# A change to a kernel

A Trainium2 kernel in raw Bass. Each change is traced through the code before it is run; then its result is given, and at the end why.

## The inputs

The reference program's inputs, by name, type and shape:

~~~text
x: float32 [8, 512, 256]
ctx_1024: float32 [8, 1601, 256]
L0_attn_past_kv: float32 [16, 16, 16]
L0_attn_W_qkv: float32 [256, 768]
L0_attn_gn_weight: float32 [16]
L0_attn_gn_bias: float32 [16]
L0_xattn_Wq: float32 [256, 256]
L0_xattn_bq: float32 [256]
L0_xattn_Wk: float32 [256, 256]
L0_xattn_bk: float32 [256]
L0_xattn_Wv: float32 [256, 256]
L0_xattn_bv: float32 [256]
L0_xattn_Wo: float32 [256, 256]
L0_xattn_bo: float32 [256]
L0_ffn_gate_w: float32 [8, 256]
L0_ffn_lb_bias: float32 [8]
L0_ffn_expert_gate_w: float32 [8, 128, 256]
L0_ffn_expert_up_w: float32 [8, 128, 256]
L0_ffn_expert_down_w: float32 [8, 256, 128]
L0_ffn_shared_gate_w: float32 [256, 256]
L0_ffn_shared_up_w: float32 [256, 256]
L0_ffn_shared_down_w: float32 [256, 256]
~~~

## The kernel

This version passes the check below. Parts that the changes do not touch are left out, as marked.

~~~python
from contextlib import ExitStack
import numpy as np
import concourse.bass as bass
from concourse import mybir
F32 = mybir.dt.float32
BF16 = mybir.dt.bfloat16
F32R = mybir.dt.float32r
ALU = mybir.AluOpType
ACT = mybir.ActivationFunctionType
AX = mybir.AxisListType
P = 128
B, T, D, H = 8, 512, 256, 16
HD = D // H
TT = T // P
KT = D // P
HT = P // HD
NT = B * TT
S = 1601
SC = -(-S // P)
EPS = 1e-5
def widths(total, step):
    return [min(step, total - i) for i in range(0, total, step)]
R_BANKS = 6
SPLIT_PASSES = ((1, 0), (0, 1), (0, 0))
Y_BANKS = (7, 6)
R_ITEMS = 36
R_LINKS = 19
def retention(nc, x_all, ln2, io):
    with ExitStack() as ctx:
        def sb(name, shape, dt=F32):
            return ctx.enter_context(nc.sbuf_tensor(name, shape, dt))
        def sem(name):
            return ctx.enter_context(nc.semaphore(name))
        ps = ctx.enter_context(nc.psum_tensor("r_ps", [P, 8, 512], F32))
# ... lines 35 to 85 left out
        NCONST = 10
        block = ctx.enter_context(nc.Block())
        @block.sync
        def _(sp):
            sp.dma_start(x_all[:, 0:TT, :], io["x"][0].rearrange("(n p) d -> p n d", p=P)).then_inc(x_loaded, 16)
            sp.dma_start(ident[:], io["ident"]).then_inc(ident_loaded, 16)
            sp.dma_start(wqkv[:], io["wqkv"].rearrange("(k p) n -> p k n", p=P)).then_inc(rw_loaded, 16)
            for t, name in ((kscale, "kscale"), (qdecay, "qdecay"), (headmask, "headmask"),
                            (blockmask, "blockmask"), (chunkdecay, "chunkdecay"), (meanw, "meanw"),
                            (decay, "decay"), (past, "past"), (gw, "gw"), (gb, "gb")):
                sp.dma_start(t[:], io[name]).then_inc(consts, 16)
            for b in range(1, B):
                sp.wait_ge(x_loaded, 16 * b)
                sp.dma_start(x_all[:, b * TT:(b + 1) * TT, :],
                             io["x"][b].rearrange("(n p) d -> p n d", p=P)).then_inc(x_loaded, 16)
        @block.tensor
        def _(pe):
            def v_of(c, f):
                return vz[:, c, f * HT // 2:(f + 1) * HT // 2, 0:4:3, :]
            def turn_y(b):
                pe.wait_ge(y_ready, (b + 1) * KT)
                if not (isinstance(b, int) and b == 0):
                    pe.wait_ge(x1_ready, b * 2)
                for half in range(2):
                    for t in range(2):
                        for f in range(KT):
                            m = pe.transpose(ps[:, Y_BANKS[half], t * D + f * P:t * D + (f + 1) * P],
                                             y[:, f, (2 * half + t) * P:(2 * half + t + 1) * P], ident[:])
                    m.then_inc(y_filled, 1)
            def stats(b):
                pe.wait_ge(stats_ready, b + 1)
                pe.matmul(ps[:, R_BANKS, 0:2], meanw[:], rs2[:], start=True, stop=True).then_inc(stats_filled, 1)
            def turn_rows(b, bank):
                pe.wait_ge(xn_ready, b + 1)
                for f in range(KT):
                    o = bank()
                    for t in range(TT):
                        m = pe.transpose(ps[:, o, t * P:(t + 1) * P], xn[:, t, f * P:(f + 1) * P], ident[:])
                    m.then_inc(filled, 1)
            def product(out_, lhs, rhs):
                for n, (l, r) in enumerate(SPLIT_PASSES):
                    for kk in range(KT):
                        m = pe.matmul(out_, lhs(l, kk), rhs(r, kk), start=n == 0 and kk == 0,
                                      stop=n == len(SPLIT_PASSES) - 1 and kk == KT - 1)
                return m
            def batch(b, last=False):
# ... lines 132 to 134 left out
                def bank():
                    if not (first and KT + k[0] < R_BANKS):
                        pe.wait_ge(drained, start + (k[0] - R_BANKS + 1))
                    k[0] += 1
                    return (KT + k[0] - 1) % R_BANKS
                pe.wait_ge(drained, start if first else start - 1)
                for part in range(2):
                    if part and not first:
# ... lines 143 to 156 left out
                def scores(c):
                    for f in range(KT):
                        if c == 0:
                            pe.wait_ge(q_wide, b * KT * HT + (f + 1) * HT)
                        for half in range(2):
                            o = bank()
                            pe.matmul(ps[:, o, :], kT[:, f, c * P:(c + 1) * P],
                                      qwide[:, f, 4 * half:4 * half + 4, c * P:(c + 1) * P],
                                      start=True, stop=True).then_inc(filled, 1)
                def states(c):
                    for f in range(KT):
                        o = bank()
                        pe.matmul(ps[:, o, 0:P], kd[:, c, f * P:(f + 1) * P],
                                  v_of(c, f), start=True, stop=True).then_inc(filled, 1)
                def output(c):
# ... lines 172 to 181 left out
                    for f in range(KT):
                        for odd in range(2):
                            for pair in range(HT // 2):
                                h = f * HT + 2 * pair + odd
                                m = pe.matmul(ps[32 * pair:32 * (pair + 1), o, f * P:(f + 1) * P],
                                              vz[:, c, h // 2, 2 * odd:2 * odd + 2, :].rearrange("p x d -> p (x d)"),
                                              probs[:, c % 2, h, :], start=False,
                                              stop=f == KT - 1 and odd == 1 and pair == HT // 2 - 1,
                                              tile_position=(0, 32 * pair), skip_group_check=True)
                    m.then_inc(filled, 1)
                probs_item = [12, 18, 25, 32]
# ... lines 193 to 218 left out
            def root(n):
                act.wait_ge(var_ready, n)
                nc.scalar.activation(std[:], var[:], ACT.Sqrt).then_inc(std_ready, 1)
            def widen(b, f):
                act.wait_ge(drained, KT + b * R_ITEMS + (f + 1))
                for h in range(HT):
                    ins = nc.scalar.activation(qwide[:, f, h, :], qT[:, f, :], ACT.Copy, scale=headmask[:, h:h + 1])
                    ins.then_inc(q_wide, 1)
# ... lines 227 to 251 left out
            def decay_q(b):
                pool.wait_ge(drained, KT + b * R_ITEMS + KT)
                qd = qdecay[:].unsqueeze(2).broadcast_to([P, KT, TT, P])
                nc.gpsimd.tensor_tensor(qg[:].rearrange("p k (c t) -> p k c t", c=TT),
                                        qT[:].rearrange("p k (c t) -> p k c t", c=TT), qd,
                                        ALU.mult).then_inc(q_decayed, 1)
            def group_norm(b):
                pool.wait_ge(affine_ready, b + 1)
                nc.gpsimd.tensor_tensor(pool_carrier[:], ga[:], gbm[:], ALU.add)
                for f in range(KT):
                    nc.gpsimd.tensor_scalar(y[:, f, :], rT[:, f, :], ga[:, f:f + 1], gbm[:, f:f + 1],
                                            ALU.mult, ALU.add).then_inc(y_ready, 1)
# ... lines 264 to 269 left out
        def _(dve):
            steps = [0]
            base = [0]
            def link(ins):
                steps[0] += 1
                ins.then_inc(link_r, 1)
                dve.wait_ge(link_r, base[0] + steps[0])
            def carry_wait():
                nc.vector.memset(carrier[:], 0.0)
            def row_moments(b):
                for t in range(TT):
                    ins = nc.vector.bn_stats(bst[:, t, :], x_all[:, bass.ds(b * TT + t, 1), :].rearrange("p o d -> p (o d)"))
                link(ins)
                carry_wait()
                for t in range(TT):
                    ins = nc.vector.bn_aggr(lmv[:, t, :], bst[:, t, :])
                link(ins)
                nc.vector.tensor_scalar(var[:], lmv[:, :, 1], EPS, None, ALU.add).then_inc(var_ready, 1)
            def normalise_moments(b):
                dve.wait_ge(x_loaded, b * 16 + 16)
                row_moments(b)
            def normalise(b, n):
                dve.wait_ge(std_ready, n)
                link(nc.vector.reciprocal(rstd[:], std[:]))
                for t in range(TT):
                    ins = nc.vector.tensor_scalar(xn[:, t, :], x_all[:, bass.ds(b * TT + t, 1), :].rearrange("p o d -> p (o d)"),
                                                  lmv[:, t, 0:1], rstd[:, t:t + 1], ALU.subtract, ALU.mult)
                ins.then_inc(xn_ready, 1)
            def second_moments(b):
                for half in range(2):
                    dve.wait_ge(y_filled, b * 2 + (half + 1))
                    xb = x_all[:, bass.ds(b * TT + 2 * half, 2), :]
                    nc.vector.tensor_tensor(xb, xb, ps[:, Y_BANKS[half], :].rearrange("p (t d) -> p t d", t=2),
                                            ALU.add).then_inc(x1_ready, 1)
                dve.wait_ge(x1_ready, b * 2 + 2)
                carry_wait()
                row_moments(b)
            def keep_second(b, n):
                out = ln2[:, bass.ts(b, TT), :]
                nc.vector.tensor_copy(out[:, :, 0], lmv[:, :, 0])
                dve.wait_ge(std_ready, n)
                link(nc.vector.reciprocal(out[:, :, 1], std[:]))
            def batch_moments(items):
                dve.wait_ge(drained, items)
                carry_wait()
                link(nc.vector.bn_aggr(rmv[:], rbst[:]))
                nc.vector.tensor_copy(rs2[:, 0:1], rmv[:, 0:1])
                nc.vector.scalar_tensor_tensor(out=rs2[:, 1:2], in0=rmv[:, 0:1], scalar=rmv[:, 0:1],
                                               in1=rmv[:, 1:2], op0=ALU.mult, op1=ALU.add).then_inc(stats_ready, 1)
            def batch_variance(b):
                dve.wait_ge(stats_filled, b + 1)
                link(nc.vector.tensor_copy(gs2[:], ps[:, R_BANKS, 0:2]))
                link(nc.vector.tensor_scalar(rmv[:, 0:1], gs2[:, 0:1], gs2[:, 0:1], None, ALU.mult))
                link(nc.vector.tensor_scalar(rmv[:, 1:2], gs2[:, 1:2], rmv[:, 0:1], EPS, ALU.subtract, ALU.add))
                nc.vector.tensor_copy(var[:], rmv[:, 1:2].broadcast_to([P, TT])).then_inc(var_ready, 1)
            def batch_affine(n):
                dve.wait_ge(std_ready, n)
                link(nc.vector.reciprocal(rstd[:], std[:]))
                link(nc.vector.tensor_scalar(ga[:], gw[:], rstd[:, 0:1], None, ALU.mult))
                link(nc.vector.tensor_scalar(gbm[:], ga[:], gs2[:, 0:1], None, ALU.mult))
                nc.vector.tensor_tensor(gbm[:], gb[:], gbm[:], ALU.subtract).then_inc(affine_ready, 1)
            def keep_xnT(f, o):
                link(nc.vector.tensor_copy(xnT[0][:, f, :], ps[:, o, :]))
                nc.vector.tensor_tensor(xnT[1][:, f, :], ps[:, o, :], xnT[0][:, f, :],
                                        ALU.subtract).then_inc(drained, 1)
            def batch(b, roots, first=False, last=False):
                k = [0]
                start = KT + b * R_ITEMS
                def item():
                    dve.wait_ge(filled, start + (k[0] + 1))
                    k[0] += 1
                    return (KT + k[0] - 1) % R_BANKS
# ... lines 342 to 355 left out
                def scores(c):
                    for f in range(KT):
                        for half in range(2):
                            h = f * HT + half * 4
                            nc.vector.tensor_tensor(probs[:, c % 2, h:h + 4, :],
                                                    ps[:, item(), :].rearrange("p (h t) -> p h t", h=4),
                                                    decay[:, h:h + 4, :], ALU.mult).then_inc(drained, 1)
                def states(c):
                    for f in range(KT):
                        o = item()
                        if c == 0:
                            nc.vector.tensor_tensor(state[:, 1, f, :], ps[:, o, 0:P], blockmask[:],
                                                    ALU.mult).then_inc(drained, 1)
                        else:
                            link(nc.vector.tensor_tensor(stmp[:], ps[:, o, 0:P], blockmask[:], ALU.mult))
                            nc.vector.scalar_tensor_tensor(out=state[:, c + 1, f, :], in0=state[:, c, f, :],
                                                           scalar=chunkdecay[:, f:f + 1], in1=stmp[:],
                                                           op0=ALU.mult, op1=ALU.add).then_inc(drained, 1)
                            dve.wait_ge(drained, start + k[0])
                def output(c):
                    o = item()
                    nc.vector.tensor_copy(rT[:, :, c * P:(c + 1) * P],
                                          ps[:, o, 0:D].rearrange("p (f t) -> p f t", f=KT))
                    nc.vector.bn_stats(rbst[:, c, :], ps[:, o, 0:D]).then_inc(drained, 1)
# ... lines 380 to 392 left out
                if not last:
                    normalise(b + 1, roots + (1 if first else 3))
                scores(3)
                states(2)
# ... lines 397 to 430 left out
G = 4
GH = H // G
KPARTS = [1, 0, 0]
QPARTS = [0, 1, 0]
NB = len(KPARTS)
XR = NB * HD
MR = 2
ROWS = 64
PAIRS = GH // 2
FULL = S // 512
TAIL_AT = FULL * 512 - 1
TAIL = S - TAIL_AT
W_BANKS = 3
COLS = [(i * 512, w) for i, w in enumerate(widths(S, 512))]
V_RUNS = [(0, 2), (2, 2), (4, 2), (6, 2), (8, 2), (10, 1), (11, 1), (12, 1)]
SPLITS = KT + KT * len(COLS)
AHEAD = 4
SHIFT_CHUNK = SC - 3
K_CHUNKS = (2, 4, 6, 8)
V_CHUNKS = ((1, 9), (1, 11), (2, 9), (2, 11), (3, 2), (3, 4), (3, 6), (3, 8))
BY_ACT = ("xnT", "q", "k", "v", "shift", "oT")
def maxima_items(g):
    out = []
    for pair in range(PAIRS):
        out += [("max", g, pair, half, t, i) for t in range(TT) for i in range(FULL) for half in range(2)]
        out += [("tails", g, pair, half) for half in range(2)]
    return out
def projection_items():
    q = [("xnT", f) for f in range(KT)] + [("q", f) for f in range(KT)]
    k = [[("k", f, i) for i in range(len(COLS))] for f in range(KT)]
    v = [("v", i) for i in range(len(V_RUNS))]
    return q, k, v
def work_of(prev, following):
# ... lines 464 to 478 left out
        for (g, c), item in zip(V_CHUNKS, v):
# ... lines 480 to 486 left out
    for g in range(G):
        if g < G - 1 or following:
# ... lines 489 to 491 left out
            for c in range(SC - AHEAD):
                n = 2 * -(-len(todo) // (2 * (SC - AHEAD - c)))
                front[g][c] += todo[0:2]
                mid[g][c] += todo[2:n]
# ... lines 496 to 504 left out
def order(plan):
    return [item for group in plan for chunk in group for part in chunk for item in part]
def prologue_items():
    q, k, v = projection_items()
    return q + k[0] + v + k[1] + maxima_items(0) + [("shift", 0)]
def drains(items, by_act):
    return sum((item[0] in BY_ACT) == by_act for item in items)
PLANS = {"first": work_of(False, True), "mid": work_of(True, True), "last": work_of(True, False)}
PROLOGUE = prologue_items()
N_PRO, N_FIRST, N_MID = len(PROLOGUE), len(order(PLANS["first"])), len(order(PLANS["mid"]))
X_LINKS = 14
S_ITEMS = 2 * SC * G
def cross_attention(nc, x_all, ln2, io):
    assert N_MID % W_BANKS == 0
    with ExitStack() as ctx:
        def sb(name, shape, dt=F32):
            return ctx.enter_context(nc.sbuf_tensor(name, shape, dt))
        def sem(name):
            return ctx.enter_context(nc.semaphore(name))
        ps = ctx.enter_context(nc.psum_tensor("x_ps", [P, 8, 512], F32))
        PV, WORK = 4, 5
# ... lines 526 to 550 left out
        k_dram = nc.dram_tensor("k_parts", [B, KT, 2, P, S], F32, kind="Internal").ap()
        q_dram = nc.dram_tensor("q_parts", [B, KT, 2, P, T], F32, kind="Internal").ap()
# ... lines 553 to 562 left out
        NCONST = 9
        NSET = 2 * G + 3
        MLOADS = 16 * GH
        KQ = 16 * 2 * NB * 2
        def at_start(b, counted):
            pro, first, mid = (counted(items) for items in (PROLOGUE, order(PLANS["first"]), order(PLANS["mid"])))
            return pro if isinstance(b, int) and b == 0 else b * mid + (pro + first - mid)
        def drained(b, by_act):
            return at_start(b, lambda items: drains(items, by_act))
        def after(b, kind, item):
            items = order(PLANS[kind])
            by_act = item[0] in BY_ACT
            return drained(b, by_act) + drains(items[:items.index(item) + 1], by_act)
        def after0(item):
            return drains(PROLOGUE[:PROLOGUE.index(item) + 1], item[0] in BY_ACT)
        def bank_of(b, n):
            return WORK + ((N_PRO if isinstance(b, int) and b == 0 else N_PRO + N_FIRST) + n) % W_BANKS
        def split(engine, ops, dst, b1, n, count, w):
            engine.wait_ge(drained_a, count)
            whole = rest[:, n % 2, 0:w]
            ops.tensor_tensor(dst(0), whole, zero[:].broadcast_to([P, w]), ALU.add).then_inc(split_step, 1)
            engine.wait_ge(split_step, b1 * SPLITS + (n + 1))
            ops.tensor_tensor(dst(1), whole, dst(0), ALU.subtract).then_inc(split_done, 1)
            engine.wait_ge(split_done, b1 * SPLITS + (n + 1))
        def split_q(engine, ops, b1, f, count):
            if not (isinstance(b1, int) and b1 == 0):
                engine.wait_ge(q_spilled, b1 * 16)
            split(engine, ops, lambda j: qp[:, f, j, :], b1, f, count, T)
        def split_k(engine, ops, b1, f, i, count):
            c, w = COLS[i]
            if f:
                engine.wait_ge(k_spilled[0], b1 * 16 + 16)
            elif not (isinstance(b1, int) and b1 == 0):
                engine.wait_ge(k_spilled[1], b1 * 16)
            split(engine, ops, lambda j: kp[:, j, c:c + w], b1, KT + f * len(COLS) + i, count, w)
        block = ctx.enter_context(nc.Block())
        @block.sync
        def _(sp):
            for t, name in ((ident, "ident"), (bq, "bq"), (bk, "bk"), (bv, "bv"), (bo, "bo")):
                sp.dma_start(t[:], io[name]).then_inc(consts, 16)
            for t, name in ((wq, "wq"), (wk, "wk"), (wv, "wv"), (wo, "wo")):
                sp.dma_start(t[:], io[name].rearrange("(k p) n -> p k n", p=P)).then_inc(consts, 16)
            def load_ctx(b):
                sp.dma_start(ctxT[:], io["ctxT"][b].rearrange("(k p) c -> p k c", p=P)).then_inc(ctx_loaded, 16)
            def spill_q(b):
                sp.wait_ge(split_done, b * SPLITS + KT)
                sp.dma_start(q_dram[b].rearrange("k j p t -> p (k j) t"),
                             qp[:].bitcast(F32).rearrange("p k j t -> p (k j) t")).then_inc(q_spilled, 16)
            def spill_k(b, f):
                sp.wait_ge(split_done, b * SPLITS + KT + (f + 1) * len(COLS))
                sp.dma_start(k_dram[b, f].rearrange("j p t -> p j t"), kp[:].bitcast(F32)).then_inc(k_spilled[f], 16)
            def load_group(b, g):
                f, lo = g // 2, (g % 2) * GH * HD
                if lo == 0:
                    sp.wait_ge(k_spilled[f], b * 16 + 16)
                    if f == 0:
                        sp.wait_ge(q_spilled, b * 16 + 16)
                for dst, src, parts in ((qst[g], q_dram, QPARTS), (kst[g], k_dram, KPARTS)):
                    for half in range(2):
                        for n, part in enumerate(parts):
                            at = half * ROWS + n * HD
                            rows = src[b, f, part, lo:lo + GH * HD, :].rearrange("(j h d) c -> h d j c", h=2, d=HD)
                            sp.dma_start(dst[at:at + HD, :, :].bitcast(F32), rows[half]).then_inc(kq_loaded[g], 16)
            def attended(b, g):
                sp.wait_ge(s_filled, b * S_ITEMS + (g + 1) * 2 * SC)
            def load_shift(g, done):
                sp.wait_ge(drained_a, done)
                for j in range(GH):
                    at = (j % 2) * ROWS + XR
                    sp.dma_start(qst[g][at:at + MR, j // 2, :].bitcast(F32),
                                 mrows[j * MR:(j + 1) * MR, :].bitcast(F32)).then_inc(m_loaded, 16)
            load_ctx(0)
            sp.wait_ge(ones_set, NSET)
            spill_q(0)
            for f in range(KT):
                spill_k(0, f)
                load_group(0, 2 * f)
                load_group(0, 2 * f + 1)
            load_shift(0, drains(PROLOGUE, True))
            def batch(b, kind):
                if kind != "last":
                    sp.wait_ge(drained_a, drained(b, True))
                    load_ctx(b + 1)
                if kind != "first":
                    attended(b - 1, G - 1)
                    load_group(b, G - 1)
                for g in range(G):
                    if kind != "last" and g > 1:
                        attended(b, g - 1)
                        load_group(b + 1, g - 1)
                    if g < G - 1 or kind != "last":
                        load_shift((g + 1) % G, after(b, kind, ("shift", (g + 1) % G)))
                    if kind != "last":
                        if g == 1:
                            spill_q(b + 1)
                            spill_k(b + 1, 0)
                            load_group(b + 1, 0)
                        if g == 2:
                            spill_k(b + 1, 1)
            batch(0, "first")
            with sp.Fori(1, B - 1) as b:
                batch(b, "mid")
            batch(B - 1, "last")
        @block.tensor
        def _(pe):
            pe.wait_ge(consts, 16 * NCONST)
            pe.wait_ge(ones_set, NSET)
            def tail(o, g, pair, half, t):
                rows = slice(half * ROWS, half * ROWS + XR)
                return pe.matmul(o[:, t * TAIL:(t + 1) * TAIL], qst[g][rows, pair, t * P:(t + 1) * P],
                                 kst[g][rows, pair, TAIL_AT:S], start=True, stop=True)
            def work(item, bank, b1, ready):
                o = ps[:, bank, :]
                kind = item[0]
                if kind == "xnT":
                    pe.wait_ge(xn_ready, b1 + 1)
                    for t in range(TT):
                        m = pe.transpose(o[:, t * P:(t + 1) * P], xn[:, t, item[1] * P:(item[1] + 1) * P], ident[:])
                elif kind == "q":
                    pe.wait_ge(drained_a, ready(("xnT", 1)))
                    for kk in range(KT):
                        m = pe.matmul(o, wq[:, kk, item[1] * P:(item[1] + 1) * P], xnT[:, kk, :],
                                      start=kk == 0, stop=kk == KT - 1)
                elif kind == "k":
                    pe.wait_ge(ctx_loaded, b1 * 16 + 16)
                    c, w = COLS[item[2]]
                    for kk in range(KT):
                        m = pe.matmul(o[:, 0:w], wk[:, kk, item[1] * P:(item[1] + 1) * P], ctxT[:, kk, c:c + w],
                                      start=kk == 0, stop=kk == KT - 1)
                elif kind == "v":
                    c0, n = V_RUNS[item[1]]
                    for c in range(c0, c0 + n):
                        w = min(P, S - c * P)
                        for kk in range(KT):
                            m = pe.matmul(o[0:w, (c - c0) * D:(c - c0 + 1) * D], ctxT[:, kk, c * P:c * P + w],
                                          wv[:, kk, :], start=kk == 0, stop=kk == KT - 1)
                elif kind == "max":
                    _, g, pair, half, t, i = item
                    rows = slice(half * ROWS, half * ROWS + XR)
                    m = pe.matmul(o, qst[g][rows, pair, t * P:(t + 1) * P], kst[g][rows, pair, i * 512:(i + 1) * 512],
                                  start=True, stop=True)
                elif kind == "tails":
                    _, g, pair, half = item
                    if half == 0:
                        return
                    before = ps[:, WORK + (bank - WORK - 1) % W_BANKS, :]
                    for t in range(TT):
                        m0 = tail(before, g, pair, 0, t)
                        m = tail(o, g, pair, 1, t)
                    m0.then_inc(filled, 1)
                elif kind == "shift":
                    for t in range(TT):
                        m = pe.matmul(o[0:GH * MR, t * P:(t + 1) * P], mparts[:, t, :, :], identr[:],
                                      start=True, stop=True)
                elif kind == "norm":
                    for t in range(TT):
                        m = pe.transpose(o[:, t * P:(t + 1) * P], ou[:, t * P:(t + 1) * P], ident[:])
                elif kind == "oT":
                    pe.wait_ge(drained_v, ready(("norm", G - 1)))
                    for t in range(TT):
                        m = pe.transpose(o[:, t * P:(t + 1) * P], o_all[:, t, item[1] * P:(item[1] + 1) * P],
                                         ident[:])
                elif kind == "wo":
                    pe.wait_ge(drained_a, ready(("oT", 1)))
                    for n in range(2):
                        t = 2 * item[1] + n
                        for kk in range(KT):
                            m = pe.matmul(o[:, n * D:(n + 1) * D], oT[:, kk, t * P:(t + 1) * P], wo[:, kk, :],
                                          start=kk == 0, stop=kk == KT - 1)
                m.then_inc(filled, 1)
            def wait_bank(before, n, v, a):
                by_act = before[n][0] in BY_ACT
                pe.wait_ge(drained_a if by_act else drained_v, (a if by_act else v) + drains(before[:n + 1], by_act))
            for n, item in enumerate(PROLOGUE):
                if n >= W_BANKS:
                    wait_bank(PROLOGUE, n - W_BANKS, 0, 0)
                if item == ("max", 0, 0, 0, 0, 0):
                    pe.wait_ge(kq_loaded[0], KQ)
                if item == ("shift", 0):
                    pe.wait_ge(negm_ready, 1)
                work(item, WORK + n % W_BANKS, 0, after0)
            def batch(b, kind):
                previous = {"first": PROLOGUE, "mid": order(PLANS["mid"]), "last": order(PLANS["mid"])}[kind][-W_BANKS:]
                before = previous + order(PLANS[kind])
                base_v, base_a = (drained(b, a) - drains(previous, a) for a in (False, True))
                k = [0]
                def values(g, q):
                    if q == 0:
                        if not (kind == "first" and g == 0):
                            pe.wait_ge(pv_evac, b * G + g)
                        pe.wait_ge(v_ready, b * 2 * G + 2 * (g + 1))
                    pe.wait_ge(exp_done, b * S_ITEMS + (g * 2 * SC + 2 * (q + 1)))
                    w = min(P, S - q * P)
                    for j in range(GH):
                        slot = (g * 2 * SC + 2 * q + j // 2) % 4
                        m = pe.matmul(ps[32 * j:32 * j + HD + 1, PV, :], vst[g][0:w, q, j, :],
                                      probs[0:w, slot, j % 2, :], start=q == 0, stop=q == SC - 1)
                    m.then_inc(pv_used, 1)
                def fill(g, items):
                    for item in items:
                        if item[0] == "max" and item[2:] == (0, 0, 0, 0):
                            pe.wait_ge(kq_loaded[item[1]], (b + (item[1] <= g)) * KQ + KQ)
                        if item[0] == "shift":
                            pe.wait_ge(negm_ready, b * G + (g + 2))
                        if item[0] == "norm":
                            pe.wait_ge(pv_evac, b * G + g)
                        wait_bank(before, k[0], base_v, base_a)
                        work(item, bank_of(b, k[0]), b + 1, lambda i: after(b, kind, i))
                        k[0] += 1
                for g in range(G):
                    pe.wait_ge(m_loaded, b * MLOADS * G + MLOADS * (g + 1))
                    for c in range(SC):
                        w = min(P, S - c * P)
                        for pair in range(2):
                            n = g * 2 * SC + 2 * c + pair
                            if not (kind == "first" and n < 2):
                                pe.wait_ge(exp_done, b * S_ITEMS + (n - 1))
                            for h in range(2):
                                rows = slice(h * ROWS, h * ROWS + XR + MR)
                                m = pe.matmul(ps[0:w, 2 * (n % 2) + h, :], kst[g][rows, pair, c * P:c * P + w],
                                              qst[g][rows, pair, :], start=True, stop=True)
                            m.then_inc(s_filled, 1)
                            fill(g, PLANS[kind][g][c][pair])
                        if c:
                            values(g, c - 1)
                    values(g, SC - 1)
            batch(0, "first")
            with pe.Fori(1, B - 1) as b:
                batch(b, "mid")
            batch(B - 1, "last")
            last = order(PLANS["last"])
            end = last + [("norm", G - 1), ("oT", 0), ("oT", 1), ("wo", 0), ("wo", 1)]
            base_v, base_a = (drained(B - 1, a) for a in (False, True))
            def ready(item):
                by_act = item[0] in BY_ACT
                return (base_a if by_act else base_v) + drains(end[:end.index(item, len(last)) + 1], by_act)
            pe.wait_ge(pv_evac, B * G)
            for n in range(len(last), len(end)):
                wait_bank(end, n - W_BANKS, base_v, base_a)
                work(end[n], bank_of(B - 1, n), B, ready)
        @block.scalar
        def _(act):
            def work(item, bank, b, b1, kind, count, shifts):
                o = ps[:, bank, :]
                later = not (isinstance(b1, int) and b1 == 0)
                if item[0] == "q":
                    keep_whole(o, bq[:, item[1]:item[1] + 1], item[1], b1, T, count)
                elif item[0] == "k":
                    _, f, i = item
                    keep_whole(o, bk[:, f:f + 1], KT + f * len(COLS) + i, b1, COLS[i][1], count)
                elif item[0] == "v":
                    c0, n = V_RUNS[item[1]]
                    w = min(P, S - c0 * P)
                    if c0 == 0 and later:
                        act.wait_ge(v_ready, b1 * 2 * G)
                    act.wait_ge(filled, count)
                    nc.scalar.activation(v_all[0:w, c0:c0 + n, :], o[0:w, 0:n * D].rearrange("p (c d) -> p c d", c=n),
                                         ACT.Copy).then_inc(drained_a, 1)
                elif item[0] == "xnT":
                    if kind == "mid":
                        act.wait_ge(drained_v, after(b, kind, ("wo", 1)))
                    act.wait_ge(filled, count)
                    nc.scalar.activation(xnT[:, item[1], :], o, ACT.Copy).then_inc(drained_a, 1)
                elif item[0] == "oT":
                    act.wait_ge(filled, count)
                    nc.scalar.activation(oT[:, item[1], :], o, ACT.Copy).then_inc(drained_a, 1)
                elif item[0] == "shift":
                    if not (isinstance(shifts, int) and shifts == 0):
                        act.wait_ge(m_loaded, shifts * MLOADS)
                    act.wait_ge(filled, count)
                    nc.scalar.activation(mrows[:], o[0:GH * MR, :], ACT.Copy).then_inc(drained_a, 1)
            def keep_whole(o, bias, n, b1, w, count):
                if not (isinstance(b1, int) and b1 == 0 and n < 2):
                    act.wait_ge(split_done, b1 * SPLITS + (n - 1))
                act.wait_ge(filled, count)
                nc.scalar.activation(rest[:, n % 2, 0:w], o[:, 0:w], ACT.Identity, bias=bias).then_inc(drained_a, 1)
            def evacuate(groups):
                act.wait_ge(pv_used, groups)
                nc.scalar.activation(ou[:], ps[:, PV, :], ACT.Copy).then_inc(pv_evac, 1)
            act.wait_ge(consts, 16 * NCONST)
            for n, item in enumerate(PROLOGUE):
                if item[0] in BY_ACT:
                    work(item, WORK + n % W_BANKS, 0, 0, "prologue", n + 1, 0)
            def batch(b, kind):
                start = at_start(b, len)
                k = 0
                for g in range(G):
                    for c in range(SC):
                        w = min(P, S - c * P)
                        for pair in range(2):
                            n = g * 2 * SC + 2 * c + pair
                            act.wait_ge(s_filled, b * S_ITEMS + (n + 1))
                            if not (kind == "first" and n // 2 < 2):
                                act.wait_ge(pv_used, b * (S_ITEMS // 2) + (n // 2 - 1))
                            nc.scalar.activation(probs[0:w, n % 4, :, :], ps[0:w, 2 * (n % 2):2 * (n % 2) + 2, :],
                                                 ACT.Exp, scale=HD ** -0.5).then_inc(exp_done, 1)
                            if c == 0 and pair == 0 and not (kind == "first" and g == 0):
                                if g == 0:
                                    tail = order(PLANS["mid"])
                                    tail = tail[tail.index(("norm", G - 2)) + 1:]
                                    act.wait_ge(drained_v, drained(b, False) - drains(tail, False))
                                elif g > 1:
                                    act.wait_ge(drained_v, after(b, kind, ("norm", g - 2)))
                                elif kind != "first":
                                    act.wait_ge(drained_v, after(b, kind, ("wo", 1)))
                                evacuate(b * (S_ITEMS // 2) + g * SC)
                            for item in PLANS[kind][g][c][pair]:
                                if item[0] in BY_ACT:
                                    work(item, bank_of(b, k), b, b + 1, kind, start + (k + 1), b * G + (g + 1))
                                k += 1
            batch(0, "first")
            with act.Fori(1, B - 1) as b:
                batch(b, "mid")
            batch(B - 1, "last")
            act.wait_ge(drained_v, after(B - 1, "last", ("norm", G - 2)))
            evacuate(B * (S_ITEMS // 2))
            n = len(order(PLANS["last"]))
            for i, item in enumerate([("norm", G - 1), ("oT", 0), ("oT", 1)]):
                if item[0] in BY_ACT:
                    work(item, bank_of(B - 1, n + i), B - 1, B, "end", at_start(B - 1, len) + n + i + 1, 0)
        @block.gpsimd
        def _(pool):
            nc.gpsimd.memset(zero[:], 0.0).then_inc(ones_set, 1)
            for g in range(G):
                nc.gpsimd.memset(kst[g][:].bitcast(F32), 1.0).then_inc(ones_set, 1)
            for g in range(G):
                nc.gpsimd.memset(vst[g][:], 1.0).then_inc(ones_set, 1)
            def splits(b1, at):
                for f in range(KT):
                    split_q(pool, nc.gpsimd, b1, f, at(("q", f)))
                for f in range(KT):
                    for i in range(len(COLS)):
                        split_k(pool, nc.gpsimd, b1, f, i, at(("k", f, i)))
            def place_v(g):
                for rows, lo, hi in ((P, 0, SC - 1), (S - (SC - 1) * P, SC - 1, SC)):
                    cols = slice(g * GH * HD, (g + 1) * GH * HD)
                    nc.gpsimd.tensor_tensor(
                        vst[g][0:rows, lo:hi, :, 0:HD],
                        v_all[0:rows, lo:hi, cols].rearrange("p c (j d) -> p c j d", d=HD),
                        bv[0:rows, cols].rearrange("p (j d) -> p j d", d=HD).unsqueeze(1).broadcast_to(
                            [rows, hi - lo, GH, HD]), ALU.add).then_inc(v_ready, 1)
            pool.wait_ge(ones_set, NSET)
            pool.wait_ge(consts, 16 * NCONST)
            pool.wait_ge(drained_a, after0(("v", len(V_RUNS) - 1)))
            for g in range(G):
                place_v(g)
            def batch(b, kind):
                if kind != "first":
                    pool.wait_ge(pv_used, b * (S_ITEMS // 2))
                    place_v(G - 1)
                if kind != "last":
                    splits(b + 1, lambda item: after(b, kind, item))
                    pool.wait_ge(drained_a, after(b, kind, ("v", len(V_RUNS) - 1)))
                    for g in range(G - 1):
                        pool.wait_ge(pv_used, b * (S_ITEMS // 2) + SC * (g + 1))
                        place_v(g)
            batch(0, "first")
            with pool.Fori(1, B - 1) as b:
                batch(b, "mid")
            batch(B - 1, "last")
        @block.vector
        def _(dve):
            steps, base = [0], [0]
            def link(ins):
                steps[0] += 1
                ins.then_inc(link_x, 1)
                dve.wait_ge(link_x, base[0] + steps[0])
            def normalise(b):
                for t in range(TT):
                    row = bass.ds(b * TT + t, 1)
                    ins = nc.vector.tensor_scalar(
                        xn[:, t, :], x_all[:, row, :].rearrange("p o d -> p (o d)"),
                        ln2[:, row, 0:1].rearrange("p o d -> p (o d)"), ln2[:, row, 1:2].rearrange("p o d -> p (o d)"),
                        ALU.subtract, ALU.mult)
                ins.then_inc(xn_ready, 1)
            def shift_of(count, shifts):
                dve.wait_ge(drained_v, count)
                if not (isinstance(shifts, int) and shifts == 0):
                    dve.wait_ge(m_loaded, shifts * MLOADS)
                link(nc.vector.tensor_reduce(out=negm[:].rearrange("p t j -> p j t"), in_=mx[:], axis=AX.X, op=ALU.max,
                                             negate=True))
                link(nc.vector.tensor_copy(mparts[:, :, :, 0], negm[:]))
                nc.vector.tensor_tensor(mparts[:, :, :, 1], negm[:], mparts[:, :, :, 0],
                                        ALU.subtract).then_inc(negm_ready, 1)
            def work(item, bank, b1, filled_at, count, shifts):
                o = ps[:, bank, :]
                kind = item[0]
                dve.wait_ge(filled, filled_at)
                if kind == "max":
                    _, g, pair, half, t, i = item
                    j = 2 * pair + half
                    ins = nc.vector.tensor_reduce(out=mx[:, j, t, i:i + 1], in_=o, axis=AX.X, op=ALU.max)
                elif kind == "tails":
                    _, g, pair, half = item
                    j = 2 * pair + half
                    ins = nc.vector.tensor_reduce(out=mx[:, j, :, FULL], in_=o[:, 0:TT * TAIL].rearrange("p (t c) -> p t c", t=TT),
                                                  axis=AX.X, op=ALU.max)
                elif kind == "norm":
                    g = item[1]
                    o4 = o.rearrange("p (t j e) -> p t j e", t=TT, j=GH)
                    link(nc.vector.reciprocal(rden[:], o4[:, :, :, HD]))
                    ins = nc.vector.tensor_tensor(
                        o_all[:, :, g * GH * HD:(g + 1) * GH * HD].rearrange("p t (j d) -> p t j d", d=HD),
                        o4[:, :, :, 0:HD], rden[:].unsqueeze(3).broadcast_to([P, TT, GH, HD]), ALU.mult)
                elif kind == "wo":
                    link(nc.vector.tensor_tensor(otmp, o.rearrange("p (n d) -> p n d", n=2),
                                                 bo[:].unsqueeze(1).broadcast_to([P, 2, D]), ALU.add))
                    xb = x_all[:, bass.ds((b1 - 2) * TT + 2 * item[1], 2), :]
                    ins = nc.vector.tensor_tensor(xb, xb, otmp, ALU.add)
                ins.then_inc(drained_v, 1)
                if kind == "wo":
                    dve.wait_ge(drained_v, count)
                if kind == "tails" and item[2:] == (PAIRS - 1, 1):
                    shift_of(count, shifts)
            dve.wait_ge(consts, 16 * NCONST)
            nc.vector.memset(ps[:, PV, :], 0.0).then_inc(ones_set, 1)
            nc.vector.tensor_copy(identr[:], ident[:]).then_inc(ones_set, 1)
            normalise(0)
            dve.wait_ge(ones_set, NSET)
            for n, item in enumerate(PROLOGUE):
                if item[0] == "q":
                    split_q(dve, nc.vector, 0, item[1], after0(item))
                elif item[0] == "k":
# ... lines 986 to 988 left out
            def batch(b, kind):
                start = at_start(b, len)
                items = order(PLANS[kind])
                k = 0
                for g in range(G):
                    for c in range(SC):
                        if g == 0 and c == 5 and kind != "last":
                            if kind == "mid":
                                dve.wait_ge(drained_a, after(b, kind, ("oT", 1)))
                            else:
                                dve.wait_ge(drained_a, after0(("xnT", 1)))
                            normalise(b + 1)
                        for part in PLANS[kind][g][c]:
                            for item in part:
                                if item == ("norm", 0) and kind != "last":
                                    dve.wait_ge(drained_a, after(b, kind, ("xnT", 1)))
                                if item[0] not in BY_ACT:
                                    count = drained(b, False) + drains(items[:k + 1], False)
                                    work(item, bank_of(b, k), b + 1, start + (k + 1), count, b * G + (g + 1))
                                k += 1
# ... lines 1009 to 1016 left out
            batch(B - 1, "last")
            n = len(order(PLANS["last"]))
            v = at_start(B - 1, lambda items: drains(items, False)) + drains(order(PLANS["last"]), False)
            for i, item in enumerate([("norm", G - 1), ("oT", 0), ("oT", 1), ("wo", 0), ("wo", 1)]):
                if item[0] not in BY_ACT:
                    v += 1
                    work(item, bank_of(B - 1, n + i), B + 1, at_start(B - 1, len) + n + i + 1, v, 0)
E = 8
TOPK = 2
SH = 2
HID = E + SH
NG = NT // TT
UNCHOSEN = -1e30
LEAD = 2
SHARED = SH * NG
def feed_forward(nc, x_all, io, out):
    with ExitStack() as ctx:
        def sb(name, shape, dt=F32):
            return ctx.enter_context(nc.sbuf_tensor(name, shape, dt))
        def sem(name):
            return ctx.enter_context(nc.semaphore(name))
        def parts(name, shape):
            return [sb(name + part, shape, F32R) for part in ("_rounded", "_rest")]
        ps = ctx.enter_context(nc.psum_tensor("f_ps", [P, 8, 512], F32))
        GATE, UP, DOWN, MISC = 0, 2, 4, 6
# ... lines 1042 to 1086 left out
        NCONST = 6
        ROOTS = (slice(0, TT), slice(TT, NT))
        S_SPLITS = 3
        def shared_parts(part):
            return (wg[part][:, :, E * P:], wu[part][:, :, E * P:], wd[part][:, E:, :])
        def routed(w):
            return w[:, :, 0:E * P]
# ... lines 1094 to 1113 left out
        def _(pe):
            def product(out_, lhs, rhs, last=True):
                for n, (l, r) in enumerate(SPLIT_PASSES):
                    for kk in range(KT):
                        m = pe.matmul(out_, lhs(l, kk), rhs(r, kk), start=n == 0 and kk == 0,
                                      stop=last and n == len(SPLIT_PASSES) - 1 and kk == KT - 1)
                return m
            def turn(n, first=False):
                pe.wait_ge(xn_ready, n + 1)
                if not first:
                    pe.wait_ge(logits_drained, n)
                for f in range(KT):
                    for t in range(TT):
                        m = pe.transpose(ps[:, MISC + f, t * P:(t + 1) * P], xn[:, t, f * P:(f + 1) * P], ident[:])
                    m.then_inc(turned, 1)
            def to_logits(n):
                pe.wait_ge(xs_drained, n * KT + KT)
                for t in range(TT):
                    for kk in range(KT):
                        m = pe.matmul(ps[:, MISC, t * E:(t + 1) * E], xs[:, kk, t * P:(t + 1) * P],
                                      gate_w[:, kk, :], start=kk == 0, stop=kk == KT - 1)
                m.then_inc(logits_filled, 1)
# ... lines 1136 to 1150 left out
            def down(j, number, buf, start, stop, group, first=False):
                pe.wait_ge(hid_split, number + 1)
                for t in range(TT):
                    if start and not first and t % 2 == 0:
                        pe.wait_ge(down_drained, group * 2 - 2 + (t // 2 + 1))
                    for n, (l, r) in enumerate(SPLIT_PASSES):
                        m = pe.matmul(ps[:, DOWN + t // 2, (t % 2) * D:(t % 2 + 1) * D],
                                      hid[l][:, buf, t * P:(t + 1) * P], wd[r][:, j, :],
                                      start=start and n == 0 and t % 2 == 0,
                                      stop=stop and n == len(SPLIT_PASSES) - 1 and t % 2 == 1, skip_group_check=True)
                    if stop and t == 1:
                        m.then_inc(down_filled, 1)
# ... lines 1163 to 1215 left out
            def silu(number, buf, first=False):
                act.wait_ge(gate_filled, number + 1)
                if not first:
                    act.wait_ge(hid_done, number - 1)
                nc.scalar.activation(act_g[:, buf, :], ps[:, GATE + buf, :], ACT.Silu).then_inc(silu_done, 1)
            def round_hid(number, buf, first=False):
                act.wait_ge(hid_done, number + 1)
                if not first:
                    act.wait_ge(hid_used, number - 1)
                nc.scalar.activation(hid[0][:, buf, :], hid_whole[:, buf, :], ACT.Copy).then_inc(hid_rounded, 1)
            def round_xnT(n):
                for f in range(KT):
                    act.wait_ge(xs_drained, n * KT + (f + 1))
                    nc.scalar.activation(xnT[0][:, f, bass.ts(n, T)], xs[:, f, :], ACT.Copy).then_inc(xnT_rounded, 1)
# ... lines 1230 to 1271 left out
            def rest_xnT(n):
                for f in range(KT):
                    pool.wait_ge(xnT_rounded, n * KT + (f + 1))
                    cols = bass.ts(n, T)
                    nc.gpsimd.tensor_tensor(xnT[1][:, f, cols], xs[:, f, :], xnT[0][:, f, cols],
                                            ALU.subtract).then_inc(xnT_split, 1)
            def rest_hid(number, buf):
                pool.wait_ge(hid_rounded, number + 1)
                nc.gpsimd.tensor_tensor(hid[1][:, buf, :], hid_whole[:, buf, :], hid[0][:, buf, :],
                                        ALU.subtract).then_inc(hid_split, 1)
# ... lines 1282 to 1304 left out
        def _(dve):
            steps = [0]
            def link(ins):
                steps[0] += 1
                ins.then_inc(link_f, 1)
                dve.wait_ge(link_f, steps[0])
            def normalise(n):
                for t in range(TT):
                    row = bass.ds(n * TT + t, 1)
                    ins = nc.vector.tensor_scalar(
                        xn[:, t, :], x_all[:, row, :].rearrange("p o d -> p (o d)"),
                        mv[:, row, 0:1].rearrange("p o d -> p (o d)"), rstd[:, row], ALU.subtract, ALU.mult)
                ins.then_inc(xn_ready, 1)
            def keep_xs(n, first=False):
                for f in range(KT):
                    dve.wait_ge(turned, n * KT + (f + 1))
                    if not first:
                        dve.wait_ge(xnT_split, n * KT + (f + 1 - KT))
                    nc.vector.tensor_copy(xs[:, f, :], ps[:, MISC + f, :]).then_inc(xs_drained, 1)
            def keep_logits(n):
                dve.wait_ge(logits_filled, n + 1)
                nc.vector.tensor_tensor(logits[:, bass.ts(n, TT), :],
                                        ps[:, MISC, 0:TT * E].rearrange("p (t e) -> p t e", t=TT),
                                        lb[:].unsqueeze(1).broadcast_to([P, TT, E]), ALU.add).then_inc(logits_drained, 1)
            def multiply(number, buf, first=False):
                dve.wait_ge(up_filled, number + 1)
                dve.wait_ge(silu_done, number + 1)
                if not first:
                    dve.wait_ge(hid_split, number - 1)
                nc.vector.tensor_tensor(hid_whole[:, buf, :], ps[:, UP + buf, :], act_g[:, buf, :],
                                        ALU.mult).then_inc(hid_done, 1)
            def add_down(n, group, last_number):
                for half in range(2):
                    if half == 0:
                        dve.wait_ge(down_filled, group + 1)
                    else:
                        dve.wait_ge(hid_used, last_number + 1)
                    xb = x_all[:, bass.ds(n * TT + 2 * half, 2), :]
                    nc.vector.tensor_tensor(xb, xb, ps[:, DOWN + half, :].rearrange("p (t d) -> p t d", t=2),
                                            ALU.add).then_inc(down_drained, 1)
            def moments(n, tiles):
                for t in range(tiles.start, tiles.stop):
                    ins = nc.vector.bn_stats(bst[:, t, :], x_all[:, t, :])
                link(ins)
                for t in range(tiles.start, tiles.stop):
                    ins = nc.vector.bn_aggr(mv[:, t, :], bst[:, t, :])
                link(ins)
                nc.vector.tensor_scalar(mv[:, tiles, 1], mv[:, tiles, 1], EPS, None, ALU.add).then_inc(var_ready, 1)
                dve.wait_ge(std_ready, n)
                link(nc.vector.reciprocal(rstd[:, tiles], std[:, tiles]))
# ... lines 1355 to 1404 left out
            def keep_off(n):
                dve.wait_ge(off_filled, n + 1)
                nc.vector.tensor_copy(offT[0:E, :], ps[0:E, MISC, :]).then_inc(off_turned, 1)
            keep_off(0)
            add_down(NG - 1, NG - 1, SHARED - 1)
            dve.wait_ge(sums_filled, 1)
            link(nc.vector.tensor_scalar(wmean[:, E:2 * E], ps[:, MISC + 1, E:2 * E], 1.0, None, ALU.max))
            link(nc.vector.reciprocal(wmean[:, E:2 * E], wmean[:, E:2 * E]))
            link(nc.vector.tensor_tensor(wmean[:, 0:E], ps[:, MISC + 1, 0:E], wmean[:, E:2 * E], ALU.mult))
# ... lines 1414 to 1426 left out
def build(nc, io, out, stage=3):
    with ExitStack() as ctx:
        x_all = ctx.enter_context(nc.sbuf_tensor("x_all", [P, NT, D], F32))
        ln2 = ctx.enter_context(nc.sbuf_tensor("ln2", [P, NT, 2], F32))
# ... lines 1431 to 1435 left out
        else:
            with nc.semaphore("dbg") as dbg, nc.Block() as block:
                @block.sync
                def _(sp):
                    sp.dma_start(out.rearrange("b (n p) d -> p (b n) d", p=P), x_all[:]).then_inc(dbg, 16)
                    sp.wait_ge(dbg, 16)
# ... lines 1442 to 1464 left out
STAGE = 3
def kernel(**inputs):
    import ml_dtypes
    import concourse.bacc as bacc
    from concourse.bass_utils import run_bass_kernel_spmd as run
    a = {k: np.asarray(v) for k, v in inputs.items()}
    def rows(v):
        return np.broadcast_to(v[None, :], (P, v.shape[0]))
# ... lines 1473 to 1497 left out
    for name in arrays:
        arrays[name] = np.ascontiguousarray(arrays[name])
        io[name] = nc.dram_tensor("in_" + name, arrays[name].shape,
                                  mybir.dt.from_np(arrays[name].dtype), kind="ExternalInput").ap()
    out = nc.dram_tensor("out_0", (B, T, D), F32, kind="ExternalOutput").ap()
    build(nc, io, out, STAGE)
    r = run(nc, [{"in_" + n: v for n, v in arrays.items()}], core_ids=[0])
    return r.results[0]["out_0"]
~~~

## The check

Each version is built for the chip and then run in the instruction-level simulator with its race detector on. The run must end, and the outputs must be finite and agree with the reference within bounds. A version can fail by a data race, a semaphore race, a deadlock, NaN or inf, wrong values, a read of memory that it has not written, or a refusal by the build. The simulator fills memory that was never written with NaN and refuses most reads of bytes that still belong to an earlier tile.

## Change 1, to the kernel above

~~~diff
--- before.py
+++ after.py
@@ -777,12 +777,15 @@
                             n = g * 2 * SC + 2 * c + pair
                             if not (kind == "first" and n < 2):
                                 pe.wait_ge(exp_done, b * S_ITEMS + (n - 1))
-                            for h in range(2):
+                            items = PLANS[kind][g][c][pair]
+                            woven = len(items) > 1 and all(item[0] == "max" for item in items)
+                            fill(g, items[:-1] if woven else [])
+                            for h in (1, 0):
                                 rows = slice(h * ROWS, h * ROWS + XR + MR)
                                 m = pe.matmul(ps[0:w, 2 * (n % 2) + h, :], kst[g][rows, pair, c * P:c * P + w],
                                               qst[g][rows, pair, :], start=True, stop=True)
                             m.then_inc(s_filled, 1)
-                            fill(g, PLANS[kind][g][c][pair])
+                            fill(g, items[-1:] if woven else items)
                         if c:
                             values(g, c - 1)
                     values(g, SC - 1)
~~~

### Trace

1. The single hunk, inside `batch(b, kind)` of `cross_attention`'s tensor block.
 - `items = PLANS[kind][g][c][pair]` and `woven` are Python-time names, true for a slot of two or more items, all "max".
 - `fill(g, items[:-1] if woven else [])` moves all but the last max ahead of the scores. It touches PSUM banks 5 to 7, `drained_v`/`drained_a`, `kq_loaded`, `filled`.
 - `for h in (1, 0)` reverses the two score matmuls, so `s_filled` rides on h = 0.
 - The trailing `fill` takes the rest.

2. Names. Is `m` clobbered by the early fill? `work` has its own local `m`, and the h loop assigns `m` again before `m.then_inc(s_filled, 1)`. `fill` has a parameter `items` of its own, and the generator's `item` is scoped to itself. Nothing leaks.

3. Does the reversed order signal too early? For n = 0, h = 1 writes bank 1 and h = 0 writes bank 0; for n = 1, banks 3 then 2. ACT waits `s_filled` at `b * S_ITEMS + (n + 1)` and reads both banks. The Trainium skill's tensor engine page states that matmuls start and complete in program order, so h = 0's increment follows h = 1's write. The count stays one per n, with S_ITEMS = 2·13·4 = 104.

4. Row tiles: h = 0 uses rows 0 to 49, h = 1 rows 64 to 113, and max uses 48 rows from the same starts. The PSUM page forbids different row tiles in one bank at once. Scores occupy 0 to 3, PV is 4, work is 5 to 7. Consecutive max items rotate over three banks, and each reuse waits for the drain of item k-3. So neighbours such as max half 0 then score h = 1 never share a bank.

5. Score bank reuse: `pe.wait_ge(exp_done, b * S_ITEMS + (n - 1))` remains above the early fill and still precedes the score. For n = 2 it asks for 1, which is exp 0, the last reader of banks 0 and 1.

6. Item order. `items[:-1]` followed by `items[-1:]` keeps the sequence, and `k[0]` advances once per item, so `bank_of(b, k[0])`, the `filled` counts and the wait indices are unchanged. The delicate "tails" pair, whose half 0 returns without a matmul, cannot be in a woven slot, so its `before` bank still belongs to the immediately preceding item.

7. Can the early fill deadlock by waiting on something behind score n? `wait_bank` waits for item k-3.
 - If it is in the same slot, it is a max; DVE drains it on `filled` alone, with no ACT or score n needed.
 - If it is earlier and BY_ACT, ACT reaches it after exp n-1 at the latest, which needs `s_filled` = n, already issued. ACT's `evacuate` wants `pv_used` for the previous group, already issued by `values(g, SC - 1)`.
 - If it is a DVE item behind `shift_of`, that waits `m_loaded` at (b·G+g+1)·MLOADS, which PE itself awaited on entering g.
 - DVE's `normalise(b + 1)` at g = 0, c = 5 needs ACT's oT drain. The placement is in `work_of`, partly left out; an oT in any earlier slot needs only earlier scores.

8. `kq_loaded` on the first max: could that load depend on score n? For batch 1's group 1 the wait stands in batch 0 at g = 3 and is (0+1)·KQ+KQ. SP issued that load in batch 0 at g = 2 after `attended(0, 1)`. Group 3's load follows `attended(b - 1, G - 1)`, the previous batch. Group 0 of b+1, first used in g = 2, is loaded in SP's g = 1 section behind splits and a shift from earlier slots. All stand on earlier scores.

9. Are operands overwritten under the moved reads? Max in group g reads `kst`/`qst` of group g+1 mod 4 or, in the last AHEAD chunks, g+2 mod 4, rows 0 to 47 of each half. `load_shift` writes rows 48 and 49 only, after the shift drains. The next overwrite of a full group awaits `attended` or, for group 0, `after(..., ("shift", 2))`; the shift item is issued after all group 0 scores and is not woven. Moving a max earlier only widens these margins.

10. Last trips: a last batch's group 3, n = 103 included, has no max left and gives `woven` False and the old order with h reversed. `values` still runs after both pairs of a chunk, and its `exp_done` target of 2(q+1) refers to scores issued one chunk earlier.

11. Forecast: no fault found. The riskiest access is the early max write into a work bank, closed by `wait_bank(before, k[0], base_v, base_a)`; the remaining doubt is the unseen placement in `work_of`. A pass is expected.

Verdict before the run: it passes the check (chance of passing: 91 in 100).

### Result

The version passed the check. It also gave the right result on a Trainium2 chip.

## Why change 1 passed

A near version deadlocked:

~~~text
DeadlockException: Deadlock detected!
simulate(): machine quiescent with 40 timeline(s) still parked — deadlock:
  core 0 I-1770: parked on SemWait { wait: SyncWait { sync_type: semaphore, id: 127, ant_name: Some("w_drained_a"), wait_mode: sem_ge_imm, wait_value: Some(25), wait_reg: None }, receive_overhead_ns: 0 }
  core 0 I-2523: parked on SemWait { wait: SyncWait { sync_type: semaphore, id: 127, ant_name: Some("w_drained_a"), wait_mode: sem_ge_imm, wait_value: Some(22), wait_reg: None }, receive_overhead_ns: 29 }
[cut]
~~~

From that version to this one:

~~~diff
--- before.py
+++ after.py
@@ -779,5 +779,5 @@
                                 pe.wait_ge(exp_done, b * S_ITEMS + (n - 1))
                             items = PLANS[kind][g][c][pair]
-                            woven = len(items) > 1 and items[-1][0] == "max"
+                            woven = len(items) > 1 and all(item[0] == "max" for item in items)
                             fill(g, items[:-1] if woven else [])
                             for h in (1, 0):
~~~

The easiest break is the early `fill`: it runs before score n, so nothing in it may need ACT work that follows score n. ACT drains a slot's items only after `act.wait_ge(s_filled, b * S_ITEMS + (n + 1))` and the exp. The guard `all(item[0] == "max" for item in items)` leaves only items that DVE drains after `filled`. An ACT item three places back lies in an earlier slot, whose scores are already issued.

The near version tested only `items[-1][0] == "max"`, so ACT items standing before a final max could go early. A later early item then waits on `drained_a`, through `wait_bank`. That closes a cycle: PE waits for ACT, and ACT waits for the score behind PE's wait.

The prologue's ACT items number 2 xnT + 2 q + 8 k + 8 v + 1 shift = 21. The parked wait for 22 is therefore the first batch's first ACT drain, and 25 its fourth. The message names no engine; PE is likely the one at 22. The rule comes from the code's waits and queue order; the message shows the resulting deadlock.

Reversing h is safe because matmuls complete in program order, a skill page rule.

The trace in hindsight. Step 7 decided it: a same-slot item is a max drained by DVE, and an earlier ACT item needs only scores already issued. A detail is false. Step 10 says the target "refers to scores issued one chunk earlier"; for `values(g, SC - 1)`, q = 12, the scores belong to chunk 12, just issued. The order is still safe. Step 7 leaves out ACT's `drained_v` waits before `evacuate` and DVE's wait before `("norm", 0)`. Steps 7 to 9 lean on placement in `work_of`, partly left out. The simulator pass settles that doubt for deadlock in the simulator; the separate chip run gave the right result.

To carry over. When queued work moves ahead of the instruction another engine waits for, check every moved item, not just the last: none may need a drain that engine performs only after that wait.
